# A change to a kernel

A Trainium2 kernel in raw Bass. Each change is traced through the code before it is run; then its result is given, and at the end why.

## The inputs

From the reference program:

~~~python
kernel_name = 'mk_seq_postln_d2_jaxref_r8_c25c16'
~~~

The reference program's inputs, by name, type and shape:

~~~text
L0_attn_x: float32 [8, 256, 128]
L0_attn_Wqkv: float32 [128, 384]
L0_attn_bqkv: float32 [384]
L0_attn_Wproj: float32 [128, 128]
L0_attn_bproj: float32 [128]
L0_ffn_W_exp: float32 [128, 512]
L0_ffn_b_exp: float32 [512]
L0_ffn_up_weights: float32 [9, 256, 2, 2]
L0_ffn_up_bias: float32 [512]
L0_ffn_down_weights: float32 [9, 256, 2, 2]
L0_ffn_W_con: float32 [512, 128]
L0_ffn_b_con: float32 [128]
L0_ffn_down_bias: float32 [128]
L1_attn_Wqa: float32 [128, 64]
L1_attn_Wqb: float32 [64, 128]
L1_attn_Wkva: float32 [128, 32]
L1_attn_Wkvb: float32 [32, 64]
L1_attn_Wout: float32 [128, 128]
L1_attn_bout: float32 [128]
L1_ffn_w_gate: int32 [384, 128]
L1_ffn_w_up: int32 [384, 128]
L1_ffn_w_down: int32 [128, 384]
~~~

## The kernel

This version passes the check below. Parts that the changes do not touch are left out, as marked.

~~~python
import numpy as np
import concourse.bass as bass
from concourse import mybir
from contextlib import ExitStack
NB = 8
T = 256
W = 128
P = 128
H = 16
D = W // H
TOK = NB * T
NT = TOK // P
QT = T // P
HU = 512
HC = HU // P
LOW = 7
HS = 384
SC = HS // P
DEQUANT = float(np.float32(1.0 / 127.0))
QLORA, KVLORA, KVH = 64, 32, 4
FT = 512
NF = TOK // FT
FS = FT // P
EPS = 1e-5
SCALE = float(D) ** -0.5
MASKED = -1e30
BATCHES = 2 * NB
HEADS = BATCHES * H
QUADS = HEADS // 4
STRIPS, GROUPS, STRIP = 4, 4, 32
ROWS, MAXROW = D, STRIP - 1
QK_RING, V_RING, E_RING, S_RING = 4, 3, 4, 3
VCOL, VPAD, BLOCK = 32, 264, 32
FAC = 2 ** (LOW + 1) - 2
LEAD = 14
AT_QK, AT_QKIN, AT_ROPE = (-34, -40, -44), -28, -34
AT_MT, AT_V, AT_PV = (-6, 2), ((-8, -2), (0, 0)), (12, 20)
AT_NORM, AT_ATT, AT_PROJ, AT_LN, AT_XT = 22, 24, 26, 28, 32
AT_UP1, AT_DN1, AT_LN1 = (34, 38, 44), 46, 56
AT_UP0, AT_GELU, AT_DN0, AT_LN0, AT_XT0 = (50, 54, 64, 66), 66, (70, 72), 74, 80
BXU, BXD, TURN, JOIN, BV, XB_AT, WF_AT, LATE = (4, 6), 16, 32, 22, 0, 14, 38, -2
FIRST, FINAL = AT_QK[2], HEADS + 44
STEPS = range(FIRST, FINAL, 2)
FIRST_AT, EARLY, FILL = (FIRST, -12, -8, -4), (None, -10, 2), 8
def batch_at(g, offset, layers=(0, 1)):
    b, rest = divmod(g - offset, H)
    return b if rest == 0 and 0 <= b < BATCHES and b // NB in layers else None
def by_layer(g, offsets):
    found = [batch_at(g, offsets[l], (l,)) for l in range(2)]
    return found[0] if found[0] is not None else found[1]
def projected_at(g):
    if g in EARLY:
        return EARLY.index(g)
    b = batch_at(g, AT_QK[2])
    if b is not None and len(EARLY) <= b < BATCHES - 1 and b % 2 == 1:
        return b
    b = by_layer(g, AT_QK)
    return b if b is not None and b >= len(EARLY) and (b % 2 == 0 or b == BATCHES - 1) else None
def values_at(g):
    for l in range(2):
        for parity in range(2):
            b = batch_at(g, AT_V[l][parity], (l,))
            if b is not None and b % 2 == parity:
                return b
    return None
def loads_of(b):
    return b // QK_RING + (1 if b % QK_RING else 0)
def half_at(g, offsets):
    for t in range(2):
        if (b := batch_at(g, offsets[t])) is not None:
            return 2 * b + t
    return None
def tile_at(g, offset):
    n, rest = divmod(g - offset, 2 * H)
    return n if rest == 0 and 0 <= n < NF else None
def block_kernel(nc, x_nat, x_t, ones, wfirst, bfirst, wqk0, wv0, bqk0, bv0, wproj, bproj, u0, d0, fac_u, fac_d, bfw, bup, bcon, bdown,
                 wqa_t, wqb, wkva_t, wkvb, wout, bout, rope_c, rope_s, wi_all, ident, causal, out):
    F32, I32 = mybir.dt.float32, mybir.dt.int32
    ALU = mybir.AluOpType
    ACT = mybir.ActivationFunctionType
    AX = mybir.AxisListType
    ctx = ExitStack()
    with ctx:
        def sb(name, shape, dt=F32):
            return ctx.enter_context(nc.sbuf_tensor(name, shape, dt))
        def sem(name):
            return ctx.enter_context(nc.semaphore(name))
        wfirst_sb = sb("wfirst_sb", [P, GROUPS, 2, W])
        bfirst_sb = sb("bfirst_sb", [P, GROUPS, 2])
# ... lines 90 to 123 left out
        mask_sb = sb("mask_sb", [P, T])
        half = sb("half", [P, FS])
        warm = sb("warm", [P, 1])
        xt = sb("xt", [P, TOK])
        xb = sb("xb", [P, NT, W])
        qk = sb("qk", [P, 2, 2, T])
        ry = sb("ry", [P, 2, T])
        rs = sb("rs", [P, 2, T])
        QK = sb("QK", [P, QK_RING, GROUPS, 2, T])
        V = sb("V", [P, V_RING, 4, VPAD])
        mx = sb("mx", [P, 2, QT, 8])
        mt = sb("mt", [8, 2, T])
        masked_s = sb("masked_s", [P, 2, T + P])
        E = sb("E", [P, E_RING, 4, 2 * T])
# ... lines 138 to 141 left out
        NA, N0, N1 = [{"r": sb(f"r_{k}", [P, n, W]), "stats": sb(f"stats_{k}", [P, n, 6]), "mv": sb(f"mv_{k}", [P, n, 2]),
                       "ve": sb(f"ve_{k}", [P, n]), "nm": sb(f"nm_{k}", [P, n]), "rstd": sb(f"rstd_{k}", [P, n]),
                       "ln": sb(f"ln_{k}", [P, 2, n, W])}
                      for k, n in (("a", QT), ("f", FS), ("g", QT))]
# ... lines 146 to 149 left out
        SM = [ctx.enter_context(nc.psum_tensor(f"SM{i}", [P, 512], F32)) for i in range(S_RING)]
        ST = [ctx.enter_context(nc.psum_tensor(f"ST{i}", [P, 512], F32)) for i in range(S_RING)]
        G = [ctx.enter_context(nc.psum_tensor(f"G{i}", [P, 512], F32)) for i in range(2)]
        ld = {n: sem(f"ld_{n}") for n in ("x0", "x", "first", "groups", "qk", "v", "id", "bf", "up", "bv", "bvc", "xb", "proj", "l1", "next", "rope", "gate")}
        zeros_ready, v_clean, half_ready = sem("zeros_ready"), sem("v_clean"), sem("half_ready")
        bv_ready, bproj_ready, xb0_ready, bnext_ready = sem("bv_ready"), sem("bproj_ready"), sem("xb0_ready"), sem("bnext_ready")
        last_ready = sem("last_ready")
        bv_ps, filled = sem("bv_ps"), sem("filled")
        idle_ready, first_ps, first_out = sem("idle_ready"), sem("first_ps"), sem("first_out")
        path_ready = [sem(f"path_ready{i}") for i in range(2)]
        mid_ready = sem("mid_ready")
        bx_ps, bx_out, bd_ps, bd_out = sem("bx_ps"), sem("bx_out"), sem("bd_ps"), sem("bd_out")
# ... lines 162 to 164 left out
        A = {n: sem(f"a_{n}") for n in (
# ... lines 166 to 170 left out
        F1 = {n: sem(f"f1_{n}") for n in (
            "up_ps", "th_ready", "hid_ready", "down_ps", "res_done", "var_ready", "ln_ready")}
        qk_in = [sem(f"qk_in{i}") for i in range(QK_RING)]
# ... lines 174 to 177 left out
        g_bank = {}
        block = ctx.enter_context(nc.Block())
        def over_partitions(vec):
            return vec.rearrange("(a n) -> a n", a=1).broadcast_to([P, W])
        def layer(b):
            return b // NB
        def place(m):
            b, h = divmod(m, H)
            return b, h // STRIPS, h % STRIPS
        @block.sync
        def _(sp):
            sp.dma_start(xt[:, 0:T], x_t[:, 0:T]).then_inc(ld["x0"], 16)
            sp.dma_start(wqk_sb[:, :, :], wqk0).then_inc(ld["qk"], 16)
            sp.dma_start(bqk_sb[:, :], bqk0).then_inc(ld["qk"], 16)
            sp.dma_start(xt[:, T:TOK], x_t[:, T:TOK]).then_inc(ld["x"], 16)
            sp.dma_start(id32[:, :], ident).then_inc(ld["id"], 16)
            sp.dma_start(wv_sb[:, :], wv0).then_inc(ld["v"], 16)
# ... lines 195 to 200 left out
            for b in range(1, QK_RING):
                sp.wait_ge(zeros_ready, b)
                sp.dma_start(QK[MAXROW:P:STRIP, b, :, 1, :], ones).then_inc(ones_in[b], 16)
            late = [(ld["xb"], xb[:, :, :], x_nat)]
            late += [(ld["next"], dst[:, :], over_partitions(src))
# ... lines 206 to 211 left out
            for g in STEPS:
                if (n := half_at(g - 2, AT_MT)) is not None:
                    b, t = divmod(n, 2)
                    sp.wait_ge(A["mt_ready"], n + 1)
                    sp.dma_start(QK[MAXROW:P:STRIP, b % QK_RING, 2 * t:2 * t + 2, 0, :], mt[:, n % 2, :]).then_inc(m_in[n % 4], 16)
                b = projected_at(g - 2)
                if b is None or layer(b) == 1:
                    b = batch_at(g, AT_QKIN, (1,))
                if b is not None and b != 1:
                    if layer(b) == 0:
                        sp.wait_ge(A["qk_out"], 2 * b)
                    else:
                        sp.wait_ge(A["rotated"], b - NB + 1)
                    if b < QK_RING:
                        sp.wait_ge(zeros_ready, b)
                    else:
                        sp.wait_ge(A["st_ps"], H * (b - QK_RING + 1))
                    for j in range(STRIPS):
                        sp.dma_start(QK[STRIP * j:STRIP * j + ROWS, b % QK_RING, :, :, :], qk[j:P:STRIPS, b % 2, :, :])\
                            .then_inc(qk_in[b % QK_RING], 16)
                if (b := projected_at(g - 2)) is not None and layer(b) == 1:
                    sp.wait_ge(A["y_out"], b - NB + 1)
                    if b > NB:
                        sp.wait_ge(A["rotated"], b - NB)
                    for lo in (0, P // 2):
                        hi = P // 2 - lo
                        sp.dma_start(rs[lo:lo + P // 2, :, :], ry[hi:hi + P // 2, :, :]).then_inc(swapped[b % 2], 16)
                if 0 <= (i := (g - LATE) // 2) < len(late):
                    loaded, dst, src = late[i]
# ... lines 241 to 248 left out
        def _(pe):
            claims = []
            last_reader = {}
            def claim(task, semaphore, value, g=0):
                banks = G + SM + ST if g >= HEADS else G
                i = len(claims) % len(banks)
                if i in last_reader:
                    pe.wait_ge(*last_reader[i])
                elif i >= len(G) + S_RING:
                    pe.wait_ge(A["exp_done"], HEADS)
                elif i >= len(G):
                    pe.wait_ge(A["max_done"], HEADS)
                claims.append(task)
                last_reader[i] = (semaphore, value)
                g_bank[task] = banks[i]
                return banks[i]
            def max_scores(m, c):
                b, r, j = place(m)
                if c == 1:
                    if b == 0 and j == 0:
                        pe.wait_ge(first_out, 2 * (r + 1))
                    elif m % H == 0:
                        pe.wait_ge(qk_in[b % QK_RING], 16 * STRIPS * loads_of(b))
                    if m >= S_RING:
                        pe.wait_ge(A["max_done"], m - S_RING + 1)
                rows = slice(STRIP * j, STRIP * j + MAXROW)
                q = QK[rows, b % QK_RING, r, 0, c * P:(c + 1) * P]
                if layer(b) == 0:
                    cols, keys = slice(c * T, (c + 1) * T), slice(0, T)
                else:
                    cols, keys = (slice(T, T + P), slice(0, P)) if c == 0 else (slice(0, T), slice(0, T))
                ins = nc.tensor.matmul(SM[m % S_RING][:, cols], q, QK[rows, b % QK_RING, r, 1, keys], start=True, stop=True)
                if c == 0:
                    ins.then_inc(A["sm_ps"], 1)
            def exp_scores(m, c):
                b, r, j = place(m)
                if c == 0:
                    if m % 8 == 0:
                        n = m // 8
                        pe.wait_ge(m_in[n % 4], 16 * (n // 4 + 1))
                    if m % H == 0 and 0 < b < QK_RING:
                        pe.wait_ge(ones_in[b], 16)
                    if m >= S_RING:
                        pe.wait_ge(A["exp_done"], m - S_RING + 1)
                    else:
                        pe.wait_ge(filled, m + FILL - S_RING + 1)
                rows = slice(STRIP * j, STRIP * (j + 1))
                q0 = c * P if layer(b) == 1 else 0
                ins = nc.tensor.matmul(ST[m % S_RING][:, c * T:(c + 1) * T - q0], QK[rows, b % QK_RING, r, 1, c * P:(c + 1) * P],
                                       QK[rows, b % QK_RING, r, 0, q0:T], start=True, stop=True)
                if c == 1:
                    ins.then_inc(A["st_ps"], 1)
            def filler(m, c):
                j = m % STRIPS
                rows = slice(STRIP * j, STRIP * j + MAXROW)
                if c == 0 and m >= S_RING - FILL:
                    pe.wait_ge(filled, m + FILL - S_RING + 1)
                ins = nc.tensor.matmul(ST[m % S_RING][:, c * T:(c + 1) * T], QK[rows, 0, 0, 1, c * P:(c + 1) * P],
                                       QK[rows, 0, 0, 0, :], start=True, stop=True)
                if c == 1:
                    ins.then_inc(filled, 1)
            def scores(g):
                for long in range(2):
                    for m in (g + LEAD, g + LEAD + 1):
                        if 0 <= m < HEADS:
                            max_scores(m, 1 - long)
                    for m in (g, g + 1):
                        if 0 <= m < HEADS:
                            exp_scores(m, long)
                        elif -FILL <= m < 0:
                            filler(m, long)
            pe.wait_ge(idle_ready, 1)
            for i in range(S_RING):
                nc.tensor.matmul(ST[i][:, :], idle[:, 0:P], idle[:, :], start=True, stop=True)
            for g in STEPS:
                scores(g)
                for r in range(GROUPS):
                    if g == FIRST_AT[r]:
                        bank = claim(("first", r), first_out, 2 * (r + 1))
                        if r == 0:
                            pe.wait_ge(ld["x0"], 16)
                            pe.wait_ge(ld["first"], 32)
                        elif r == 1:
                            pe.wait_ge(ld["groups"], 16)
                        for s in range(2):
                            ins = nc.tensor.matmul(bank[:, s * T:(s + 1) * T], wfirst_sb[:, r, s, :], xt[:, 0:T], start=True, stop=True)
                        ins.then_inc(first_ps, 1)
                if (n := half_at(g, AT_MT)) is not None:
                    bank = claim(("mt", n), A["mt_ready"], n + 1)
                    if n == 0:
                        pe.wait_ge(ld["id"], 16)
                    pe.wait_ge(A["max_done"], 8 * (n + 1))
                    for q in range(QT):
                        ins = nc.tensor.transpose(bank[0:8, q * P:(q + 1) * P], mx[:, n % 2, q, :], id32[:, :])
                    ins.then_inc(A["mt_ps"], 1)
                for c in range(HC):
                    if (n := tile_at(g, AT_UP0[c])) is not None:
# ... lines 346 to 350 left out
                        nc.tensor.matmul(bank[:, :], wup[:, c * P:(c + 1) * P], xt[:, n * FT:(n + 1) * FT],
                                         start=True, stop=True).then_inc(F0["up_ps"], 1)
                for c in range(SC):
                    if (b := batch_at(g, AT_UP1[c], (1,))) is not None:
                        i = b - NB
                        bank = claim(("up1", i, c), F1["hid_ready"], SC * i + c + 1, g)
                        if c == 0:
# ... lines 358 to 360 left out
                        for s in range(2):
                            ins = nc.tensor.matmul(bank[:, s * T:(s + 1) * T], wf[:, s, c * P:(c + 1) * P],
                                                   xt[:, i * T:(i + 1) * T], start=True, stop=True)
                        ins.then_inc(F1["up_ps"], 1)
                for half_tile in range(2):
                    if (n := tile_at(g, AT_DN0[half_tile])) is not None:
                        bank = claim(("dn0", n, half_tile), F0["res_done"], 2 * n + half_tile + 1)
                        if half_tile == 0:
                            pe.wait_ge(F0["hid_ready"], n + 1)
                            if n == 0:
                                pe.wait_ge(bd_out, 1)
# ... lines 372 to 377 left out
                if (b := batch_at(g, AT_DN1, (1,))) is not None:
                    i = b - NB
                    bank = claim(("dn1", i), F1["res_done"], i + 1, g)
                    pe.wait_ge(F1["hid_ready"], SC * (i + 1))
                    for q in range(QT):
                        for c in range(SC):
                            ins = nc.tensor.matmul(bank[:, q * W:(q + 1) * W], hid1[:, i % 2, c, q * P:(q + 1) * P],
                                                   wf[:, 2, c * W:(c + 1) * W], start=(c == 0), stop=(c == SC - 1))
                    ins.then_inc(F1["down_ps"], 1)
                if (b := batch_at(g, AT_PROJ)) is not None:
                    bank = claim(("proj", b), A["res_done"], b + 1, g)
# ... lines 389 to 397 left out
                if (b := batch_at(g, AT_XT)) is not None:
                    bank = claim(("xt", b), A["xt_ready"], b + 1, g)
                    pe.wait_ge(A["ln_ready"], b + 1)
                    for q in range(QT):
                        ins = nc.tensor.transpose(bank[:, q * P:(q + 1) * P], NA["ln"][:, b % 2, q, :], id32[:, :])
                    ins.then_inc(A["xt_ps"], 1)
                if (n := tile_at(g, AT_XT0)) is not None:
                    bank = claim(("xt0", n), F0["xt_ready"], n + 1)
# ... lines 406 to 435 left out
                if (n := half_at(g, AT_PV)) is not None:
                    b, t = divmod(n, 2)
                    bank = claim(("pv", n), A["turned"], n + 1, g)
                    if layer(b) == 0:
                        pe.wait_ge(A["exp_done"], 8 * (n + 1))
                    else:
                        pe.wait_ge(A["masked"], 4 * (n - 2 * NB + 1))
                    if t == 0:
                        pe.wait_ge(A["v_ready"], b + 1)
                    for e in range(2):
                        for k in range(QT):
                            q0 = k * P if layer(b) == 1 else 0
                            for j in range(STRIPS):
                                col = VPAD * 2 * k + 256 * e + VCOL * (STRIPS * t + j)
# ... lines 450 to 454 left out
                if g == BV:
                    bank = claim("bv", bproj_ready, 1)
                    pe.wait_ge(bv_ready, 1)
                    pe.wait_ge(ld["bv"], 32)
                    nc.tensor.matmul(bank[:, 0:W], bv_all[:, :], wproj_sb[:, :], start=True, stop=True).then_inc(bv_ps, 1)
                if g == JOIN:
                    bank = claim("join", wl1_ready, 1)
                    pe.wait_ge(ld["l1"], 64)
                    nc.tensor.matmul(bank[:, 0:W], wqa_sb[:, :], wqb_sb[:, :], start=True, stop=True)
                    nc.tensor.matmul(bank[:, W:3 * W], wkva_sb[:, :], wkvb_sb[:, :], start=True, stop=True).then_inc(wl1_ps, 1)
                for i in range(2):
                    if g == BXU[i]:
# ... lines 467 to 487 left out
        def _(act):
            act.dma_start(wfirst_sb[:, 0, :, :], wfirst[:, 0, :, :]).then_inc(ld["first"], 16)
            act.dma_start(bfirst_sb[:, :, :], bfirst).then_inc(ld["first"], 16)
            act.dma_start(wfirst_sb[:, 1:GROUPS, :, :], wfirst[:, 1:GROUPS, :, :]).then_inc(ld["groups"], 16)
            act.wait_ge(half_ready, 1)
            act.activation(warm[:, :], half[:, 0:1], ACT.Exp).then_inc(act_chain, 1)
            for g in STEPS:
                for m in (g, g + 1):
                    if 0 <= m < HEADS:
                        a, j = divmod(m, 4)
# ... lines 498 to 504 left out
                if (n := half_at(g, AT_MT)) is not None:
                    act.wait_ge(A["mt_ps"], n + 1)
                    if n >= 2:
                        act.wait_ge(m_in[(n - 2) % 4], 16 * ((n - 2) // 4 + 1))
                    act.activation(mt[:, n % 2, :], g_bank["mt", n][0:8, 0:T], ACT.Copy).then_inc(A["mt_ready"], 1)
                for c in range(SC):
                    if (b := batch_at(g, AT_UP1[c], (1,))) is not None:
                        i = SC * (b - NB) + c
                        act.wait_ge(F1["up_ps"], i + 1)
                        if i >= 2:
                            act.wait_ge(F1["hid_ready"], i - 1)
                        act.activation(th[:, i % 2, :], g_bank["up1", b - NB, c][:, 0:T], ACT.Tanh, scale=0.5)\
                            .then_inc(F1["th_ready"], 1)
                if (b := batch_at(g, AT_XT)) is not None:
                    act.wait_ge(A["xt_ps"], b + 1)
                    x0 = (b % NB) * T
                    act.activation(xt[:, x0:x0 + T], g_bank["xt", b][:, 0:T], ACT.Copy).then_inc(A["xt_ready"], 1)
                if (n := tile_at(g, AT_XT0)) is not None:
                    act.wait_ge(F0["xt_ps"], n + 1)
                    act.activation(xt[:, n * FT:(n + 1) * FT], g_bank["xt0", n][:, :], ACT.Copy).then_inc(F0["xt_ready"], 1)
                for r in range(GROUPS):
                    if g == FIRST_AT[r]:
                        act.wait_ge(first_ps, r + 1)
                        if r == 0:
                            act.wait_ge(ld["first"], 32)
                        for s in range(2):
                            act.activation(QK[:, 0, r, s, :], g_bank["first", r][:, s * T:(s + 1) * T], ACT.Identity,
                                           bias=bfirst_sb[:, r, s:s + 1]).then_inc(first_out, 1)
                if (b := projected_at(g)) is not None:
                    act.wait_ge(A["qk_ps"], b)
                    if layer(b) == 0:
                        if b >= 3:
                            act.wait_ge(qk_in[(b - 2) % QK_RING], 16 * STRIPS * loads_of(b - 2))
                        elif b == 1:
                            act.wait_ge(ld["qk"], 32)
                        for s in range(2):
                            act.activation(qk[:, b % 2, s, :], g_bank["qk", b][:, s * T:(s + 1) * T], ACT.Identity,
                                           bias=bqk_sb[:, s:s + 1]).then_inc(A["qk_out"], 1)
                        if b == 1:
                            act.wait_ge(A["qk_out"], 2)
                            act.wait_ge(zeros_ready, 1)
                            for j in range(STRIPS):
                                act.dma_start(QK[STRIP * j:STRIP * j + ROWS, 1, :, :, :], qk[j:P:STRIPS, 1, :, :]).then_inc(qk_in[1], 16)
                    else:
                        if b > NB:
                            act.wait_ge(A["rotated"], b - NB)
# ... lines 551 to 561 left out
                if (n := tile_at(g, AT_GELU)) is not None:
                    act.wait_ge(F0["pre_ready"], HC * (n + 1))
                    act.activation(hid0[:, :, :], hid0[:, :, :], ACT.Gelu).then_inc(F0["hid_ready"], 1)
                if g == JOIN:
                    act.wait_ge(wl1_ps, 1)
# ... lines 567 to 580 left out
        def _(dve):
            links = [0]
            def link(ins):
                links[0] += 1
                ins.then_inc(dve_chain, 1)
                dve.wait_ge(dve_chain, links[0])
            def statistics(N, first, n, var_ready):
                for s in range(first, first + n):
                    ins = nc.vector.bn_stats(N["stats"][:, s, :], N["r"][:, s, :])
                link(ins)
                for s in range(first, first + n):
                    ins = nc.vector.bn_aggr(N["mv"][:, s, :], N["stats"][:, s, :])
                ins.then_inc(var_ready, 1)
            nc.vector.memset(idle[:, :], 0.0).then_inc(idle_ready, 1)
            def normalise_last(N, parity, ln_ready):
                for s in range(QT):
                    ins = nc.vector.tensor_scalar(N["ln"][:, parity, s, :], N["r"][:, s, :], N["mv"][:, s, 0:1],
                                                  N["rstd"][:, s:s + 1], ALU.subtract, ALU.mult)
                ins.then_inc(ln_ready, 1)
            nc.vector.memset(V[:, :, :, :], 0.0).then_inc(v_clean, 1)
            dve.wait_ge(v_clean, 1)
            for e in range(2):
                for x in range(2):
                    ones = V[:, :, 2 * x + e, :][:, :, 16 - 7 * e:16 - 7 * e + 8 * VCOL - 15]
                    ins = nc.vector.memset(ones[:, :, 0:8 * VCOL - 15:VCOL], 1.0)
                ins.then_inc(v_clean, 1)
            for g in STEPS:
                for m in (g + LEAD, g + LEAD + 1):
                    if not 0 <= m < HEADS:
                        continue
                    b, r, j = place(m)
                    n = m // 8
                    i = 2 * j + r % 2
                    dve.wait_ge(A["sm_ps"], m + 1)
                    if m % 8 == 0 and n >= 2:
                        dve.wait_ge(A["mt_ps"], n - 1)
                    bank = SM[m % S_RING]
                    if layer(b) == 0:
                        ins = nc.vector.tensor_reduce(mx[:, n % 2, :, i], bank[:, :].rearrange("p (q k) -> p q k", q=QT),
                                                      AX.X, ALU.max, negate=True)
                    else:
                        if m == NB * H:
                            dve.wait_ge(ld["rope"], 48)
                        if m >= NB * H + 2:
                            dve.wait_ge(A["max_done"], m - 1)
                        for q, lo, hi in ((1, 0, T), (0, T, T + P)):
                            ins = nc.vector.tensor_tensor_reduce(
                                out=masked_s[:, m % 2, lo:hi], in0=bank[:, lo:hi], in1=mask_sb[:, T + lo - hi:T], scale=-1.0,
                                scalar=3.0e38, op0=ALU.add, op1=ALU.min, accum_out=mx[:, n % 2, q, i:i + 1])
                    ins.then_inc(A["max_done"], 1)
                if (b := batch_at(g, AT_NORM)) is not None:
                    dve.wait_ge(A["turned"], 2 * (b + 1))
                    if b:
                        dve.wait_ge(A["at_ready"], b)
                    found = turned[:, :, :].rearrange("p t (x c) -> p (t x) c", c=BLOCK)
                    nc.vector.reciprocal(rec[:, :, :], found[:, :, 2 * D:2 * D + 2]).then_inc(A["rec_ready"], 1)
                if (b := batch_at(g, AT_ATT)) is not None:
                    dve.wait_ge(A["at_ready"], b + 1)
# ... lines 639 to 649 left out
                        nc.vector.tensor_scalar(hid0[:, c, :], g_bank["up0", n, c][:, :], bhid[:, c:c + 1], None, ALU.add)\
                            .then_inc(F0["pre_ready"], 1)
                for c in range(SC):
                    if (b := batch_at(g, AT_UP1[c], (1,))) is not None:
                        i = SC * (b - NB) + c
                        bank = g_bank["up1", b - NB, c]
                        dve.wait_ge(F1["th_ready"], i + 1)
                        if c == 0 and b >= NB + 2:
                            dve.wait_ge(F1["down_ps"], b - NB - 1)
                        if i >= 2:
                            dve.wait_ge(F1["hid_ready"], i - 1)
                        link(nc.vector.scalar_tensor_tensor(out=gated[:, i % 2, :], in0=th[:, i % 2, :], scalar=1.0,
                                                            in1=bank[:, 0:T], op0=ALU.add, op1=ALU.mult))
                        nc.vector.tensor_tensor(hid1[:, b % 2, c, :], bank[:, T:2 * T], gated[:, i % 2, :], ALU.mult)\
                            .then_inc(F1["hid_ready"], 1)
                for half_tile in range(2):
                    if (n := tile_at(g, AT_DN0[half_tile])) is not None:
                        i = 2 * n + half_tile
                        dve.wait_ge(F0["down_ps"], i + 1)
                        dve.wait_ge(A["xb_ready"], 2 * (n + 1))
                        if n:
                            dve.wait_ge(F0["ln_ready"], n)
                        part = slice(2 * half_tile, 2 * half_tile + 2)
                        nc.vector.tensor_tensor(N0["r"][:, part, :], g_bank["dn0", n, half_tile][:, 0:T].rearrange("p (s w) -> p s w", s=2),
                                                xb[:, 2 * i:2 * i + 2, :], ALU.add).then_inc(F0["res_done"], 1)
                        dve.wait_ge(F0["res_done"], i + 1)
                        statistics(N0, 2 * half_tile, 2, F0["var_ready"])
                if (b := batch_at(g, AT_DN1, (1,))) is not None:
                    i = b - NB
                    dve.wait_ge(F1["down_ps"], i + 1)
                    dve.wait_ge(A["ln_ready"], b + 1)
                    if i:
                        dve.wait_ge(F1["ln_ready"], i)
                    nc.vector.tensor_tensor(N1["r"][:, :, :], g_bank["dn1", i][:, 0:T].rearrange("p (q w) -> p q w", q=QT),
                                            NA["ln"][:, b % 2, :, :], ALU.add).then_inc(F1["res_done"], 1)
                    dve.wait_ge(F1["res_done"], i + 1)
                    statistics(N1, 0, QT, F1["var_ready"])
                    if b == BATCHES - 1:
                        dve.wait_ge(last_ready, 2)
                        dve.wait_ge(stored[i % 2], 16 * (i // 2))
                        normalise_last(N1, i % 2, F1["ln_ready"])
                if (b := batch_at(g, AT_PROJ)) is not None:
# ... lines 692 to 696 left out
                    if b:
                        dve.wait_ge(A["ln_ready"], b)
                    x0 = QT * (b % NB)
                    nc.vector.tensor_tensor(NA["r"][:, :, :], g_bank["proj", b][:, 0:T].rearrange("p (q w) -> p q w", q=QT),
                                            xb[:, x0:x0 + QT, :], ALU.add).then_inc(A["res_done"], 1)
                    dve.wait_ge(A["res_done"], b + 1)
                    statistics(NA, 0, QT, A["var_ready"])
                    if b == BATCHES - 1:
                        dve.wait_ge(last_ready, 1)
                        dve.wait_ge(A["xt_ps"], b - 1)
                        dve.wait_ge(F1["res_done"], b - NB - 1)
                        normalise_last(NA, b % 2, A["ln_ready"])
                if (n := half_at(g, AT_PV)) is not None:
                    b, t = divmod(n, 2)
                    dve.wait_ge(A["pv_ps"], n + 1)
                    if b:
                        dve.wait_ge(A["at_ready"], b)
                    nc.vector.transpose(turned[:, t, :], g_bank["pv", n][:, 0:T]).then_inc(A["turned"], 1)
                if g == BV - 2:
                    dve.wait_ge(ld["id"], 16)
                    dve.wait_ge(ld["bvc"], 16)
                    nc.vector.tensor_scalar(bv_all[:, :], id32[:, :], 0.0, bv_sb[:, 0:1], ALU.mult, ALU.add).then_inc(bv_ready, 1)
                if g == BV:
                    dve.wait_ge(bv_ps, 1)
                    nc.vector.tensor_tensor(bproj_sb[:, :], g_bank["bv"][:, 0:W], bproj_sb[:, :], ALU.add).then_inc(bproj_ready, 1)
        @block.gpsimd
        def _(pool):
            links = [0]
            def link(ins):
                links[0] += 1
                ins.then_inc(pool_chain, 1)
                pool.wait_ge(pool_chain, links[0])
            def inverse(N, n):
                link(nc.gpsimd.tensor_scalar(N["ve"][:, :], N["mv"][:, :, 1], 1.0, EPS, ALU.mult, ALU.add))
                return nc.gpsimd.tensor_tensor(N["rstd"][:, :], N["ve"][:, :], half[:, 0:n], ALU.pow)
            def normalise(N, n, parity, ln_ready):
                nc.gpsimd.tensor_scalar(N["nm"][:, :], N["mv"][:, :, 0], -1.0, 0.0, ALU.mult, ALU.add)
                link(inverse(N, n))
                for s in range(n):
                    ins = nc.gpsimd.tensor_scalar(N["ln"][:, parity, s, :], N["r"][:, s, :], N["nm"][:, s:s + 1],
                                                  N["rstd"][:, s:s + 1], ALU.add, ALU.mult)
                ins.then_inc(ln_ready, 1)
# ... lines 739 to 751 left out
            def mix(src, dst, c, stage, n, done):
                def weight(i, chunks=slice(0, HC)):
                    w = bfw_sb[:, c, stage, i, chunks].unsqueeze(2)
                    return w.broadcast_to([P, w.shape[1], n])
                nc.gpsimd.tensor_tensor(own[:, :, 0:n], src, weight(0), ALU.mult)
                pairs = (slice(0, HC, 2), slice(1, HC, 2)) if stage == 0 else (slice(0, 2), slice(2, HC))
                for here, there in (pairs, pairs[::-1]):
                    ins = nc.gpsimd.tensor_tensor(other[:, here, 0:n], src[:, there], weight(1, here), ALU.mult)
                link(ins)
                ins = nc.gpsimd.tensor_tensor(dst, own[:, :, 0:n], other[:, :, 0:n], ALU.add)
                ins.then_inc(done, 1)
# ... lines 763 to 854 left out
def _features():
    d, h = np.meshgrid(np.concatenate([np.arange(0, D, 2), np.arange(1, D, 2)]), np.arange(H), indexing="ij")
    return d.ravel(), h.ravel()
def _value_order():
    e, s, j, d = (x.ravel() for x in np.meshgrid(np.arange(2), np.arange(2), np.arange(STRIPS), np.arange(D), indexing="ij"))
    j2, s2, e2, d2 = (x.ravel() for x in np.meshgrid(np.arange(STRIPS), np.arange(2), np.arange(2), np.arange(D), indexing="ij"))
    return (8 * s + 4 * e + j, d), (8 * s2 + 4 * e2 + j2) * D + d2
# ... lines 862 to 887 left out
def _pair_layout(up_weights, down_weights):
    f = np.arange(HU)
    out = np.empty((HU, 2, 2, 2), np.float32)
    for i in range(2):
        s = LOW + i
        k, j = (f >> (s + 1) << s) + f % (1 << s), f >> s & 1
        out[:, 0, i, 0], out[:, 0, i, 1] = up_weights[s, k, j, j], up_weights[s, k, j, 1 - j]
        out[:, 1, i, 0], out[:, 1, i, 1] = down_weights[s, k, j, j], down_weights[s, k, 1 - j, j]
    return out.reshape(HC, P, 2, 2, 2).transpose(1, 2, 3, 4, 0)
def _arrays(a):
    d, h = _features()
    (vh, vd), rows = _value_order()
# ... lines 900 to 907 left out
    for s, cols in enumerate((q, k)):
# ... lines 909 to 935 left out
_ORDER = ["x_nat", "x_t", "ones", "wfirst", "bfirst", "wqk0", "wv0", "bqk0", "bv0", "wproj", "bproj", "u0", "d0", "fac_u", "fac_d", "bfw", "bup", "bcon",
          "bdown", "wqa_t", "wqb", "wkva_t", "wkvb", "wout", "bout", "rope_c", "rope_s", "wi_all", "ident", "causal"]
def kernel(**inputs):
    import concourse.bacc as bacc
    from concourse.bass_utils import run_bass_kernel_spmd
    arrays = _arrays({k: np.asarray(v) for k, v in inputs.items()})
    arrays = {k: np.ascontiguousarray(arrays[k]) for k in _ORDER}
    nc = bacc.Bacc("TRN2", target_bir_lowering=False, num_devices=1)
    args = [nc.dram_tensor(k, v.shape, mybir.dt.from_np(v.dtype), kind="ExternalInput").ap() for k, v in arrays.items()]
    out = nc.dram_tensor("out", (P, NT, W), mybir.dt.float32, kind="ExternalOutput").ap()
    block_kernel(nc, *args, out)
    res = run_bass_kernel_spmd(nc, [arrays], core_ids=[0]).results[0]["out"]
    return res.transpose(1, 0, 2).reshape(NB, T, W)
~~~

## The check

Each version is built for the chip and then run in the instruction-level simulator with its race detector on. The run must end, and the outputs must be finite and agree with the reference within bounds. A version can fail by a data race, a semaphore race, a deadlock, NaN or inf, wrong values, a read of memory that it has not written, or a refusal by the build. The simulator fills memory that was never written with NaN and refuses most reads of bytes that still belong to an earlier tile. The race detector takes semaphore waits and drains, with what follows from them, as order. Queue order serves between TensorE's matmuls and transposes, except in the row-tile case below; on another engine it does not order a compute instruction's write after an earlier compute instruction's read, whatever the distance. It also counts as data races, when nothing orders them, two engines on one PSUM bank and 32-partition quadrant, reads included; two matmuls from different row tiles of one tiling mode into one bank and quadrant; and two Pool instructions in which different Q7 cores both read or both write the same 16 partitions, the cores being counted from each operand's start partition. A wait on an engine's compute instruction covers its earlier compute instructions. Most reads of SBUF or PSUM bytes last written under another tensor's name are refused, padding included.

## Change 1, to the kernel above

~~~diff
--- before.py
+++ after.py
@@ -37,11 +37,13 @@
 AT_MT, AT_V, AT_PV = (-6, 2), ((-8, -2), (0, 0)), (12, 20)
 AT_NORM, AT_ATT, AT_PROJ, AT_LN, AT_XT = 22, 24, 26, 28, 32
 AT_UP1, AT_DN1, AT_LN1 = (34, 38, 44), 46, 56
+LAST_UP1, LAST_GATED = (34, 38, 40), (38, 40, 44)
 AT_UP0, AT_GELU, AT_DN0, AT_LN0, AT_XT0 = (50, 54, 64, 66), 66, (70, 72), 74, 80
 BXU, BXD, TURN, JOIN, BV, XB_AT, WF_AT, LATE = (4, 6), 16, 32, 22, 0, 14, 38, -2
-FIRST, FINAL = AT_QK[2], HEADS + 44
+AHEAD = 2 * STRIPS
+FIRST, FINAL = AHEAD - LEAD, HEADS + 44
 STEPS = range(FIRST, FINAL, 2)
-FIRST_AT, EARLY, FILL = (FIRST, -12, -8, -4), (None, -10, 2), 8
+EARLY, EARLY_V, FILL = (None, FIRST, 2), FIRST + 2, 6
 def batch_at(g, offset, layers=(0, 1)):
     b, rest = divmod(g - offset, H)
     return b if rest == 0 and 0 <= b < BATCHES and b // NB in layers else None
@@ -57,10 +59,12 @@
     b = by_layer(g, AT_QK)
     return b if b is not None and b >= len(EARLY) and (b % 2 == 0 or b == BATCHES - 1) else None
 def values_at(g):
+    if g == EARLY_V:
+        return 0
     for l in range(2):
         for parity in range(2):
             b = batch_at(g, AT_V[l][parity], (l,))
-            if b is not None and b % 2 == parity:
+            if b and b % 2 == parity:
                 return b
     return None
 def loads_of(b):
@@ -70,6 +74,9 @@
         if (b := batch_at(g, offsets[t])) is not None:
             return 2 * b + t
     return None
+def up1_at(g, c, last=LAST_UP1):
+    b = batch_at(g, AT_UP1[c], (1,))
+    return BATCHES - 2 if g - last[c] == H * (BATCHES - 2) else b if b != BATCHES - 2 else None
 def tile_at(g, offset):
     n, rest = divmod(g - offset, 2 * H)
     return n if rest == 0 and 0 <= n < NF else None
@@ -155,7 +162,7 @@
         bv_ready, bproj_ready, xb0_ready, bnext_ready = sem("bv_ready"), sem("bproj_ready"), sem("xb0_ready"), sem("bnext_ready")
         last_ready = sem("last_ready")
         bv_ps, filled = sem("bv_ps"), sem("filled")
-        idle_ready, first_ps, first_out = sem("idle_ready"), sem("first_ps"), sem("first_out")
+        idle_ready, first_ps, first_out, first_keys = sem("idle_ready"), sem("first_ps"), sem("first_out"), sem("first_keys")
         path_ready = [sem(f"path_ready{i}") for i in range(2)]
         mid_ready = sem("mid_ready")
         bx_ps, bx_out, bd_ps, bd_out = sem("bx_ps"), sem("bx_out"), sem("bd_ps"), sem("bd_out")
@@ -181,6 +188,8 @@
             return vec.rearrange("(a n) -> a n", a=1).broadcast_to([P, W])
         def layer(b):
             return b // NB
+        def max_bank(m):
+            return (SM + ST)[m % (2 * S_RING)] if m < AHEAD else SM[m % S_RING]
         def place(m):
             b, h = divmod(m, H)
             return b, h // STRIPS, h % STRIPS
@@ -217,7 +226,7 @@
                 b = projected_at(g - 2)
                 if b is None or layer(b) == 1:
                     b = batch_at(g, AT_QKIN, (1,))
-                if b is not None and b != 1:
+                if b is not None:
                     if layer(b) == 0:
                         sp.wait_ge(A["qk_out"], 2 * b)
                     else:
@@ -262,22 +271,36 @@
                 last_reader[i] = (semaphore, value)
                 g_bank[task] = banks[i]
                 return banks[i]
+            def project_group(r):
+                bank = claim(("first", r), first_out, 2 * r + 1)
+                if r == 0:
+                    pe.wait_ge(ld["x0"], 16)
+                    pe.wait_ge(ld["first"], 32)
+                elif r == 1:
+                    pe.wait_ge(ld["groups"], 16)
+                for s in range(2):
+                    ins = nc.tensor.matmul(bank[:, s * T:(s + 1) * T], wfirst_sb[:, r, s, :], xt[:, 0:T], start=True, stop=True)
+                ins.then_inc(first_ps, 1)
             def max_scores(m, c):
                 b, r, j = place(m)
                 if c == 1:
                     if b == 0 and j == 0:
-                        pe.wait_ge(first_out, 2 * (r + 1))
+                        pe.wait_ge(first_out, 2 * r + 1)
+                        if r == 0:
+                            pe.wait_ge(first_keys, 1)
                     elif m % H == 0:
                         pe.wait_ge(qk_in[b % QK_RING], 16 * STRIPS * loads_of(b))
-                    if m >= S_RING:
+                    if m >= AHEAD:
                         pe.wait_ge(A["max_done"], m - S_RING + 1)
+                    elif m >= 2 * S_RING:
+                        pe.wait_ge(A["max_done"], m - 2 * S_RING + 1)
                 rows = slice(STRIP * j, STRIP * j + MAXROW)
                 q = QK[rows, b % QK_RING, r, 0, c * P:(c + 1) * P]
                 if layer(b) == 0:
                     cols, keys = slice(c * T, (c + 1) * T), slice(0, T)
                 else:
                     cols, keys = (slice(T, T + P), slice(0, P)) if c == 0 else (slice(0, T), slice(0, T))
-                ins = nc.tensor.matmul(SM[m % S_RING][:, cols], q, QK[rows, b % QK_RING, r, 1, keys], start=True, stop=True)
+                ins = nc.tensor.matmul(max_bank(m)[:, cols], q, QK[rows, b % QK_RING, r, 1, keys], start=True, stop=True)
                 if c == 0:
                     ins.then_inc(A["sm_ps"], 1)
             def exp_scores(m, c):
@@ -301,8 +324,11 @@
             def filler(m, c):
                 j = m % STRIPS
                 rows = slice(STRIP * j, STRIP * j + MAXROW)
-                if c == 0 and m >= S_RING - FILL:
-                    pe.wait_ge(filled, m + FILL - S_RING + 1)
+                if c == 0:
+                    if m == -FILL:
+                        pe.wait_ge(A["max_done"], 2 * S_RING)
+                    elif m >= S_RING - FILL:
+                        pe.wait_ge(filled, m + FILL - S_RING + 1)
                 ins = nc.tensor.matmul(ST[m % S_RING][:, c * T:(c + 1) * T], QK[rows, 0, 0, 1, c * P:(c + 1) * P],
                                        QK[rows, 0, 0, 0, :], start=True, stop=True)
                 if c == 1:
@@ -320,19 +346,16 @@
             pe.wait_ge(idle_ready, 1)
             for i in range(S_RING):
                 nc.tensor.matmul(ST[i][:, :], idle[:, 0:P], idle[:, :], start=True, stop=True)
+            project_group(0)
+            project_group(1)
+            for r in range(2):
+                for c in (1, 0):
+                    for m in range(STRIPS * r, STRIPS * (r + 1)):
+                        max_scores(m, c)
+            project_group(2)
+            project_group(3)
             for g in STEPS:
                 scores(g)
-                for r in range(GROUPS):
-                    if g == FIRST_AT[r]:
-                        bank = claim(("first", r), first_out, 2 * (r + 1))
-                        if r == 0:
-                            pe.wait_ge(ld["x0"], 16)
-                            pe.wait_ge(ld["first"], 32)
-                        elif r == 1:
-                            pe.wait_ge(ld["groups"], 16)
-                        for s in range(2):
-                            ins = nc.tensor.matmul(bank[:, s * T:(s + 1) * T], wfirst_sb[:, r, s, :], xt[:, 0:T], start=True, stop=True)
-                        ins.then_inc(first_ps, 1)
                 if (n := half_at(g, AT_MT)) is not None:
                     bank = claim(("mt", n), A["mt_ready"], n + 1)
                     if n == 0:
@@ -351,7 +374,7 @@
                         nc.tensor.matmul(bank[:, :], wup[:, c * P:(c + 1) * P], xt[:, n * FT:(n + 1) * FT],
                                          start=True, stop=True).then_inc(F0["up_ps"], 1)
                 for c in range(SC):
-                    if (b := batch_at(g, AT_UP1[c], (1,))) is not None:
+                    if (b := up1_at(g, c)) is not None:
                         i = b - NB
                         bank = claim(("up1", i, c), F1["hid_ready"], SC * i + c + 1, g)
                         if c == 0:
@@ -378,9 +401,11 @@
                 if (b := batch_at(g, AT_DN1, (1,))) is not None:
                     i = b - NB
                     bank = claim(("dn1", i), F1["res_done"], i + 1, g)
-                    pe.wait_ge(F1["hid_ready"], SC * (i + 1))
+                    pe.wait_ge(F1["hid_ready"], SC * (i + 1) - (1 if b == BATCHES - 1 else 0))
                     for q in range(QT):
                         for c in range(SC):
+                            if q == 0 and c == SC - 1 and b == BATCHES - 1:
+                                pe.wait_ge(F1["hid_ready"], SC * (i + 1))
                             ins = nc.tensor.matmul(bank[:, q * W:(q + 1) * W], hid1[:, i % 2, c, q * P:(q + 1) * P],
                                                    wf[:, 2, c * W:(c + 1) * W], start=(c == 0), stop=(c == SC - 1))
                     ins.then_inc(F1["down_ps"], 1)
@@ -439,10 +464,12 @@
                     if layer(b) == 0:
                         pe.wait_ge(A["exp_done"], 8 * (n + 1))
                     else:
-                        pe.wait_ge(A["masked"], 4 * (n - 2 * NB + 1))
+                        pe.wait_ge(A["masked"], 4 * (n - 2 * NB + 1) - (2 if n == 2 * BATCHES - 1 else 0))
                     if t == 0:
                         pe.wait_ge(A["v_ready"], b + 1)
                     for e in range(2):
+                        if e == 1 and n == 2 * BATCHES - 1:
+                            pe.wait_ge(A["masked"], 4 * (n - 2 * NB + 1))
                         for k in range(QT):
                             q0 = k * P if layer(b) == 1 else 0
                             for j in range(STRIPS):
@@ -491,6 +518,13 @@
             act.dma_start(wfirst_sb[:, 1:GROUPS, :, :], wfirst[:, 1:GROUPS, :, :]).then_inc(ld["groups"], 16)
             act.wait_ge(half_ready, 1)
             act.activation(warm[:, :], half[:, 0:1], ACT.Exp).then_inc(act_chain, 1)
+            for r in range(GROUPS):
+                act.wait_ge(first_ps, r + 1)
+                if r == 0:
+                    act.wait_ge(ld["first"], 32)
+                for s in range(1 if r == 0 else 2):
+                    act.activation(QK[:, 0, r, s, :], g_bank["first", r][:, s * T:(s + 1) * T], ACT.Identity,
+                                   bias=bfirst_sb[:, r, s:s + 1]).then_inc(first_out, 1)
             for g in STEPS:
                 for m in (g, g + 1):
                     if 0 <= m < HEADS:
@@ -508,7 +542,7 @@
                         act.wait_ge(m_in[(n - 2) % 4], 16 * ((n - 2) // 4 + 1))
                     act.activation(mt[:, n % 2, :], g_bank["mt", n][0:8, 0:T], ACT.Copy).then_inc(A["mt_ready"], 1)
                 for c in range(SC):
-                    if (b := batch_at(g, AT_UP1[c], (1,))) is not None:
+                    if (b := up1_at(g, c)) is not None:
                         i = SC * (b - NB) + c
                         act.wait_ge(F1["up_ps"], i + 1)
                         if i >= 2:
@@ -522,14 +556,6 @@
                 if (n := tile_at(g, AT_XT0)) is not None:
                     act.wait_ge(F0["xt_ps"], n + 1)
                     act.activation(xt[:, n * FT:(n + 1) * FT], g_bank["xt0", n][:, :], ACT.Copy).then_inc(F0["xt_ready"], 1)
-                for r in range(GROUPS):
-                    if g == FIRST_AT[r]:
-                        act.wait_ge(first_ps, r + 1)
-                        if r == 0:
-                            act.wait_ge(ld["first"], 32)
-                        for s in range(2):
-                            act.activation(QK[:, 0, r, s, :], g_bank["first", r][:, s * T:(s + 1) * T], ACT.Identity,
-                                           bias=bfirst_sb[:, r, s:s + 1]).then_inc(first_out, 1)
                 if (b := projected_at(g)) is not None:
                     act.wait_ge(A["qk_ps"], b)
                     if layer(b) == 0:
@@ -540,11 +566,6 @@
                         for s in range(2):
                             act.activation(qk[:, b % 2, s, :], g_bank["qk", b][:, s * T:(s + 1) * T], ACT.Identity,
                                            bias=bqk_sb[:, s:s + 1]).then_inc(A["qk_out"], 1)
-                        if b == 1:
-                            act.wait_ge(A["qk_out"], 2)
-                            act.wait_ge(zeros_ready, 1)
-                            for j in range(STRIPS):
-                                act.dma_start(QK[STRIP * j:STRIP * j + ROWS, 1, :, :, :], qk[j:P:STRIPS, 1, :, :]).then_inc(qk_in[1], 16)
                     else:
                         if b > NB:
                             act.wait_ge(A["rotated"], b - NB)
@@ -604,30 +625,37 @@
                     ones = V[:, :, 2 * x + e, :][:, :, 16 - 7 * e:16 - 7 * e + 8 * VCOL - 15]
                     ins = nc.vector.memset(ones[:, :, 0:8 * VCOL - 15:VCOL], 1.0)
                 ins.then_inc(v_clean, 1)
+            def maximum(m):
+                b, r, j = place(m)
+                n = m // 8
+                i = 2 * j + r % 2
+                dve.wait_ge(A["sm_ps"], m + 1)
+                if m % 8 == 0 and n >= 2:
+                    dve.wait_ge(A["mt_ps"], n - 1)
+                bank = max_bank(m)
+                if layer(b) == 0:
+                    ins = nc.vector.tensor_reduce(mx[:, n % 2, :, i], bank[:, :].rearrange("p (q k) -> p q k", q=QT),
+                                                  AX.X, ALU.max, negate=True)
+                else:
+                    if m == NB * H:
+                        dve.wait_ge(ld["rope"], 48)
+                    if m >= NB * H + 2:
+                        dve.wait_ge(A["max_done"], m - 1)
+                    for q, lo, hi in ((1, 0, T), (0, T, T + P)):
+                        ins = nc.vector.tensor_tensor_reduce(
+                            out=masked_s[:, m % 2, lo:hi], in0=bank[:, lo:hi], in1=mask_sb[:, T + lo - hi:T], scale=-1.0,
+                            scalar=3.0e38, op0=ALU.add, op1=ALU.min, accum_out=mx[:, n % 2, q, i:i + 1])
+                ins.then_inc(A["max_done"], 1)
+            dve.wait_ge(first_ps, 1)
+            dve.wait_ge(ld["first"], 32)
+            nc.vector.tensor_scalar(QK[:, 0, 0, 1, :], g_bank["first", 0][:, T:2 * T], bfirst_sb[:, 0, 1:2], None, ALU.add)\
+                .then_inc(first_keys, 1)
+            for m in range(AHEAD):
+                maximum(m)
             for g in STEPS:
                 for m in (g + LEAD, g + LEAD + 1):
-                    if not 0 <= m < HEADS:
-                        continue
-                    b, r, j = place(m)
-                    n = m // 8
-                    i = 2 * j + r % 2
-                    dve.wait_ge(A["sm_ps"], m + 1)
-                    if m % 8 == 0 and n >= 2:
-                        dve.wait_ge(A["mt_ps"], n - 1)
-                    bank = SM[m % S_RING]
-                    if layer(b) == 0:
-                        ins = nc.vector.tensor_reduce(mx[:, n % 2, :, i], bank[:, :].rearrange("p (q k) -> p q k", q=QT),
-                                                      AX.X, ALU.max, negate=True)
-                    else:
-                        if m == NB * H:
-                            dve.wait_ge(ld["rope"], 48)
-                        if m >= NB * H + 2:
-                            dve.wait_ge(A["max_done"], m - 1)
-                        for q, lo, hi in ((1, 0, T), (0, T, T + P)):
-                            ins = nc.vector.tensor_tensor_reduce(
-                                out=masked_s[:, m % 2, lo:hi], in0=bank[:, lo:hi], in1=mask_sb[:, T + lo - hi:T], scale=-1.0,
-                                scalar=3.0e38, op0=ALU.add, op1=ALU.min, accum_out=mx[:, n % 2, q, i:i + 1])
-                    ins.then_inc(A["max_done"], 1)
+                    if m < HEADS:
+                        maximum(m)
                 if (b := batch_at(g, AT_NORM)) is not None:
                     dve.wait_ge(A["turned"], 2 * (b + 1))
                     if b:
@@ -650,7 +678,7 @@
                         nc.vector.tensor_scalar(hid0[:, c, :], g_bank["up0", n, c][:, :], bhid[:, c:c + 1], None, ALU.add)\
                             .then_inc(F0["pre_ready"], 1)
                 for c in range(SC):
-                    if (b := batch_at(g, AT_UP1[c], (1,))) is not None:
+                    if (b := up1_at(g, c, LAST_GATED)) is not None:
                         i = SC * (b - NB) + c
                         bank = g_bank["up1", b - NB, c]
                         dve.wait_ge(F1["th_ready"], i + 1)
@@ -662,6 +690,12 @@
                                                             in1=bank[:, 0:T], op0=ALU.add, op1=ALU.mult))
                         nc.vector.tensor_tensor(hid1[:, b % 2, c, :], bank[:, T:2 * T], gated[:, i % 2, :], ALU.mult)\
                             .then_inc(F1["hid_ready"], 1)
+                if g == H * (BATCHES - 1) + AT_LN:
+                    b = BATCHES - 1
+                    dve.wait_ge(last_ready, 1)
+                    dve.wait_ge(A["xt_ps"], b - 1)
+                    dve.wait_ge(F1["res_done"], b - NB - 1)
+                    normalise_last(NA, b % 2, A["ln_ready"])
                 for half_tile in range(2):
                     if (n := tile_at(g, AT_DN0[half_tile])) is not None:
                         i = 2 * n + half_tile
@@ -701,11 +735,6 @@
                                             xb[:, x0:x0 + QT, :], ALU.add).then_inc(A["res_done"], 1)
                     dve.wait_ge(A["res_done"], b + 1)
                     statistics(NA, 0, QT, A["var_ready"])
-                    if b == BATCHES - 1:
-                        dve.wait_ge(last_ready, 1)
-                        dve.wait_ge(A["xt_ps"], b - 1)
-                        dve.wait_ge(F1["res_done"], b - NB - 1)
-                        normalise_last(NA, b % 2, A["ln_ready"])
                 if (n := half_at(g, AT_PV)) is not None:
                     b, t = divmod(n, 2)
                     dve.wait_ge(A["pv_ps"], n + 1)
~~~

### Trace

1. The hunks, in order.
- Constants: `LAST_UP1`, `LAST_GATED`, `AHEAD` = 8, `FIRST` = 8 − 14 = −6 (was −44), `EARLY` = (None, −6, 2), `EARLY_V` = −4, `FILL` = 6.
- `values_at`: batch 0 moves to g = −4.
- `up1_at`: retimes the up1 work of batch 14.
- New semaphore `first_keys`.
- `max_bank`: heads 0 to 7 use `SM + ST`.
- SP: the `QK` load of batch 1 moves here (`qk_out`, `zeros_ready`, `qk_in[1]`).
- PE: `project_group` (banks `G`, `first_out`, `first_ps`); new waits in `max_scores` and `filler`; a prologue before the loop; `up1_at`; split waits on `hid_ready` and `masked`.
- ACT: evacuation of the "first" groups moves before the loop and skips r = 0, s = 1; `up1_at`; the batch 1 DMA goes.
- DVE: `maximum`; a new `tensor_scalar` from `g_bank["first", 0]`; `up1_at`; `normalise_last(NA, ...)` moves.

2. Banks of the prologue. `claim` with g = 0 uses `G`, `i = len(claims) % 2`. Groups 0, 1, 2, 3 get G[0], G[1], G[0], G[1]. Each is [128, 512] fp32, 2 KiB per partition, one whole bank. `project_group(0)` writes columns 0:256 and 256:512, and the second matmul raises `first_ps` to 1.

3. `first_out` counts. ACT increments once for r = 0 and twice for each later group: 1, 3, 5, 7, which is `2 * r + 1`. The waits in `max_scores` and the values stored by `claim` agree with these.

4. Readers of G[0] for group 0. ACT:
`act.wait_ge(first_ps, r + 1)`, `act.wait_ge(ld["first"], 32)`, then `act.activation(QK[:, 0, r, s, :], g_bank["first", r][:, s * T:(s + 1) * T], ...)`, reading G[0][:, 0:256] on all 128 partitions.
DVE:
`dve.wait_ge(first_ps, 1)`, `dve.wait_ge(ld["first"], 32)`, then `tensor_scalar(QK[:, 0, 0, 1, :], g_bank["first", 0][:, T:2 * T], ...)`, reading G[0][:, 256:512] on all 128 partitions.
The operands are legal: one PSUM input, an fp32 pointer scalar in SBUF, an SBUF output. The bytes were written under G[0]'s name by step 2.

5. Is one of these reads ordered after the other? ACT's earlier waits are `half_ready`, `first_ps` and `ld["first"]`. DVE's earlier waits are `v_clean`, `first_ps` and `ld["first"]`. ACT's read raises `first_out`; DVE does not wait on `first_out` before its read. DVE's read raises `first_keys`; only PE waits on it. `first_ps` = 1 follows from `idle_ready`, `ld["x0"]` and `ld["first"]`, all earlier than either read. `half_ready` is not raised in the printed DVE code before the loop, and the DVE lines up to the new instruction are contiguous, so it carries no order from DVE's read. ACT's block runs unbroken from its DMAs to the new loop. Both reads are released by the same increment. The Trainium skill, page "PSUM — Partial Sum Buffer", states that a ScalarE read and a VectorE read of one bank and quadrant collide even at disjoint columns, and that guarding goes by bank and quadrant, not by address. The check counts exactly this, reads included. This pair is unordered on every schedule: a data race on G[0], all four quadrants.

6. Can the run stop before that point? PE needs `idle_ready` (DVE's first memset), `ld["x0"]` 16 (SP's first DMA) and `ld["first"]` 32 (two ACT DMAs). All arrive with no further dependency. The race is therefore reached in the prologue.

7. Reuse of G[0] by group 2. `claim` waits on `first_out` ≥ 1, which covers ACT's read. DVE's read is covered because PE earlier ran `pe.wait_ge(first_keys, 1)` in `max_scores(0, 1)`. Group 3 waits on `first_out` ≥ 3, ACT's two reads of G[1]. Both close.

8. Prologue score matmuls. Order for r = 0: c = 1 for m = 0..3, then c = 0 for m = 0..3. Banks: m = 0, 1, 2 on SM[0..2], m = 3 on ST[0]; row strips j = 0..3, each in its own bank. For r = 1: m = 4 on ST[1], 5 on ST[2], 6 on SM[0], 7 on SM[1]. m = 6 waits on `max_done` ≥ 1 and m = 7 on ≥ 2, the readers of those banks. DVE can reach 2, since `sm_ps` reaches 4 after r = 0; no cycle. `sm_ps` rises on c = 0 in order of m, so `maximum(m)` waiting on m + 1 is the right count.
The idle matmuls write ST[0..2] with a full 128-row operand and no semaphore. Heads 3, 4, 5 now write those banks with 31-row strips behind queue order only. These are different tiling modes, so the row-tile rule as worded in the check may not apply; this stays a possible second finding, not a certain one.

9. Loop start, g = −6. `max_scores(8, 1)`: r = 2, j = 0, waits on `first_out` ≥ 5 and `max_done` ≥ 6; bank SM[2], last read by m = 2, covered. m = 9: SM[0], last m = 6, needs 7, waits 7. m = 10: SM[1], last m = 7, needs 8, waits 8. m = 12 waits on `first_out` ≥ 7. At the last head, m = 255 waits on 253, as before. DVE's `if m < HEADS` starts at m = 8, straight after `range(AHEAD)`.

10. Fillers. m = −6 on ST[0] waits on `max_done` ≥ 6, covering heads 3, 4, 5. m = −5 and −4 follow that wait on the same queue. m = −3 waits on `filled` ≥ 1, m = −1 on ≥ 3. `exp_scores` m = 0, 1, 2 wait on 4, 5, 6; six fillers give 6. The counts close.

11. Dropped steps −44 to −8. Layer 0 projections: b = 1 at −6, b = 2 at 2, b = 3 at 48 − 44 = 4. `half_at` starts at −6; batch 0's values move from −8 to −4, and `if b` removes the old slot; b = 1 stays at 14. SP sees `projected_at(g - 2)` = 1 at g = −4 and waits on `qk_out` ≥ 2 and `zeros_ready` ≥ 1, the two waits removed from ACT. Four DMAs give `qk_in[1]` 64 = 16·4·`loads_of(1)`. The Pool loop and the value code are left out and are not judged.

12. `up1_at`. It retimes `BATCHES - 2` = 14: PE and ACT at g = 258, 262, 264; DVE at 262, 264, 268. Batch 13 ends at 252, batch 15 runs at 274, 278, 284, so the counts stay in order. ACT at 264 (i = 20) waits on `hid_ready` ≥ 19, raised by DVE at 262. Claims at g ≥ 256 rotate over eight banks, so a later DVE read delays but each reuse waits on `last_reader`. No cycle shows in the printed lines.

13. Split waits. dn1 for b = 15 waits on 23, then 24 before c = 2, which is the first read of the last chunk. PV for n = 31 waits on 62, then 64 before e = 1; the lines that raise `masked` are left out. `normalise_last(NA, ...)` moves from g = 266 to 268 with its three waits, ahead of PE's `ln_ready` wait at 272.

14. Weighing. The certain fault is step 5: ScalarE and VectorE read G[0] after the same `first_ps` increment with nothing between them, in the first instructions of the run. The ST write pairing of step 8 is only possible and would be of the same class. The tail changes come far later. The forecast is a failure by data race, a PSUM bank conflict on G[0].

Verdict before the run: it fails with a data race (chance of passing: 4 in 100).

### Result

The version failed with a data race.

~~~text
PsumBankConflict: PSUM bank conflict (core 0): DVE READ(G0) and the earlier Activation READ(G0) both use PSUM bank 6, partitions 0-31, and nothing orders them: the earlier instruction is Activation instruction #5 and engine DVE is only synchronized with Activation instructions through #0.
Prior Instruction I-3184 : ACT Activation wait:S[ld_first]>=32 out=[dt.float32@QK_set:[[8192, 128], [1, 256]]] in=[dt.float32@G0_set:[[512, 128], [1, 256]], dt.float32@bfirst_sb_set:[[8, 128], [1, 1]], 1, 0] func=ActivationFunctionType.Identity  update:S[first_out]++1
Current Instruction I-4275 : DVE TensorScalarPtr wait:S[ld_first]>=32 out=[dt.float32@QK_set+256:[[8192, 128], [1, 256]]] in=[dt.float32@G0_set+256:[[512, 128], [1, 256]], dt.float32@bfirst_sb_set+1:[[8, 128], [1, 1]]] op0=AluOpType.add reverse0=False op1=AluOpType.bypass reverse1=False apply_transpose=False is_tensor_scalar_addr=False is_scalar_tensor_tensor=False is_tensor_tensor_scan=False negate_second_output=False  update:S[first_keys]++1
~~~

## Trying a fix

Step 5 found it: Activation #5 and the DVE `tensor_scalar` are the two unordered reads of G0, bank 6; `#0` confirms that DVE waits on none of ACT's compute instructions. The key half needs its own bank; SM[2], idle until head 2, keeps both evacuations parallel.

~~~diff
--- before.py
+++ after.py
@@ -280,5 +280,6 @@
                     pe.wait_ge(ld["groups"], 16)
                 for s in range(2):
-                    ins = nc.tensor.matmul(bank[:, s * T:(s + 1) * T], wfirst_sb[:, r, s, :], xt[:, 0:T], start=True, stop=True)
+                    target = SM[S_RING - 1] if r == 0 and s == 1 else bank
+                    ins = nc.tensor.matmul(target[:, s * T:(s + 1) * T], wfirst_sb[:, r, s, :], xt[:, 0:T], start=True, stop=True)
                 ins.then_inc(first_ps, 1)
             def max_scores(m, c):
@@ -649,5 +650,5 @@
             dve.wait_ge(first_ps, 1)
             dve.wait_ge(ld["first"], 32)
-            nc.vector.tensor_scalar(QK[:, 0, 0, 1, :], g_bank["first", 0][:, T:2 * T], bfirst_sb[:, 0, 1:2], None, ALU.add)\
+            nc.vector.tensor_scalar(QK[:, 0, 0, 1, :], SM[S_RING - 1][:, T:2 * T], bfirst_sb[:, 0, 1:2], None, ALU.add)\
                 .then_inc(first_keys, 1)
             for m in range(AHEAD):
~~~

ACT then reads only G[0] and DVE only SM[2]. `first_ps` still follows both matmuls. Head 2 overwrites SM[2] after PE's `first_keys` wait, and group 2 reuses G[0] after `first_out` 1, so both reuses are ordered. No count or allocation changes. The remaining risk is a second fault hidden by the early stop, in left-out value or Pool lines or in the retimed tail; the printed waits there appear to close. Chance of passing: 85 in 100.

The patched version passed the check.

The run confirms that the pair on G[0] is gone and that no second fault shows in the simulator; the patched version was not run on a chip. The patch cures the fault: the two engines now read different banks, no wait is added, and the split evacuation stays. It gives up nothing of the change. No other printed place needs the same mending. The forecast's doubts about left-out Pool and value lines did not come true.

## Why change 1 failed

The rule comes from the check and from the Trainium skill, page "PSUM — Partial Sum Buffer": two engines on one bank and 32-partition quadrant collide, reads included, even at disjoint columns. Before the change ACT alone read both halves of each group's bank. By that page a chip would be harmed as well: overlapping reads raise `PSUM_COLLISION` (status 1004) and mostly return wrong data.

The trace in hindsight. The forecast of the trace was right, and step 5 decided it. One statement of step 8 is false: heads 3, 4 and 5 do not follow the idle matmuls on ST by queue order only. `max_scores(0, 1)` waits on `first_out` and `first_keys`, which are raised only after `first_ps` = 1; that increment comes from a matmul behind the idle ones, and a wait on an engine's compute instruction covers its earlier compute instructions. The doubt built on it, which step 14 repeats, was therefore no second finding, and the patched version keeps those lines. Steps 11 and 13 left open the Pool, value and `masked` lines that are not printed; the patched version's run raised no objection to them in the simulator.

To carry over. When the evacuation of one PSUM tile is split between ScalarE and VectorE to run in parallel, check that the two parts lie in different banks or quadrants, or that one read is ordered after the other by waits, directly or through a third engine; disjoint columns and a shared wait on the producer do not suffice.
